# A change to a kernel

A Trainium2 kernel in Tile for eight cores. Each change is traced through the code before it is run; then its result is given, and at the end why.

## The inputs

From the reference program:

~~~python
kernel_name = 'mk_cond_resid_d4_seqx_r2_4bebe5'
~~~

The reference program's inputs, by name, type and shape, before any split over the cores:

~~~text
x: bfloat16 [32, 128, 2048]
cond_128: bfloat16 [32, 128]
fside_S_0: bfloat16 [128]
L0_cond_W0: bfloat16 [128, 128]
L0_cond_b0: bfloat16 [128]
L0_cond_W1: bfloat16 [128, 128]
L0_cond_b1: bfloat16 [128]
L0_cond_W2: bfloat16 [128, 8]
L0_cond_b2: bfloat16 [8]
L0_cond_weight: bfloat16 [8, 128, 128, 1]
L0_cond_bias_k: bfloat16 [8, 128]
L1_cond_weight: bfloat16 [128, 32, 9]
L1_cond_c_weight: bfloat16 [128, 128]
L2_cond_W0: bfloat16 [128, 128]
L2_cond_b0: bfloat16 [128]
L2_cond_W1: bfloat16 [128, 128]
L2_cond_b1: bfloat16 [128]
L2_cond_W2: bfloat16 [128, 8]
L2_cond_b2: bfloat16 [8]
L2_cond_weight: bfloat16 [8, 128, 128, 1]
L2_cond_bias_k: bfloat16 [8, 128]
L3_cond_W0: bfloat16 [128, 128]
L3_cond_b0: bfloat16 [128]
L3_cond_W1: bfloat16 [128, 128]
L3_cond_b1: bfloat16 [128]
L3_cond_W2: bfloat16 [128, 8]
L3_cond_b2: bfloat16 [8]
L3_cond_weight: bfloat16 [8, 128, 128, 1]
L3_cond_bias_k: bfloat16 [8, 128]
~~~

## The kernel

This version passes the check below. Lines that stand in the diff are not repeated here, as marked.

~~~python
from concourse import mybir, bass
from concourse.libnrt import PhysicalAddress, get_dma_mask_from_physical, logical_to_physical_core_id
from concourse.masks import make_identity
BF = mybir.dt.bfloat16
F32 = mybir.dt.float32
# ... lines 6 to 18 stand in the diff
        "cond_128": (("core_a", "core_b", "hbm"), None),
    }
# ... lines 21 to 257 stand in the diff
                    for i, (b, h0, n) in enumerate(ROUNDS):
                        nc.sync.dma_start(out=out[b][:, h0 : h0 + n], in_=mine[b][:, h0 : h0 + n])
                        cc.wait_inc(cc.sems[i], ENGINES_TO_RANK0, acquire=[recv[i][:]])
                        nc.sync.dma_start(out=outv[b][:, 1:8, h0 : h0 + n], in_=recv[i][:])
                else:
                    dst = logical_to_physical_core_id(arm.logical - rank, arm.node_id_4 & 1, trn_type="TRN2")
                    mask = get_dma_mask_from_physical(arm.pa.phys, dst)
                    assert bin(mask).count("1") == (16 if rank < 4 else 8), (rank, mask)
                    for i, (b, h0, n) in enumerate(ROUNDS):
                        cc.remote_dma(
                            recv[i][:, rank - 1, :], mine[b][:, h0 : h0 + n], remote_sem=cc.sems[i],
                            pid=PhysicalAddress.from_phys(dst).pnc, routing_id=arm.pa.rid, dma_engine_mask=mask,
                        )
~~~

## The check

Each version is built for the chip and then run in the instruction-level simulator with its race detector on. The run must end, and the outputs must be finite and agree with the reference within bounds. A version can fail by a data race, a semaphore race, a deadlock, NaN or inf, wrong values, a read of memory that it has not written, or a refusal by the build. The simulator fills memory that was never written with NaN and refuses most reads of bytes that still belong to an earlier tile. Tile gives a tile its slot at its first write; tiles of one tag take their slots in the order in which the code first writes them, while other ready work may be reordered; a deadlock over slots is found when the kernel is built.

## Change 1, to the kernel above

~~~diff
--- before.py
+++ after.py
@@ -6,13 +6,16 @@
 ACT = mybir.ActivationFunctionType
 ALU = mybir.AluOpType
 AX = mybir.AxisListType
+ET = mybir.EngineType
 NB = 4
 H = 2048
+X0 = 1040
 CH = [(0, 256), (256, 512), (768, 512), (1280, 512), (1792, 256)]
 ROUNDS = [(0, 0, 256), (0, 256, 512), (0, 768, 512), (0, 1280, 512), (0, 1792, 256),
           (1, 0, 768), (1, 768, 512), (1, 1280, 768),
           (2, 0, 1280), (2, 1280, 768), (3, 0, 1280), (3, 1280, 768)]
 ENGINES_TO_RANK0 = 3 * 16 + 4 * 8
+NETS = {0: "L0", 2: "L2", 3: "L3"}
 def input_shard_spec():
     return {
         "x": (("core_a", "core_b", "hbm"), None, None),
@@ -21,237 +24,340 @@
 def kernel(tc, ins, outs):
     nc = tc.nc
     x, out = ins["x"], outs[0]
+    V, S, T, G = nc.vector, nc.scalar, nc.tensor, nc.gpsimd
     with (
         tc.sbuf_pool(name="sbuf", bufs=1) as P,
         tc.sbuf_pool(name="work", bufs=3) as W,
         tc.psum_pool(name="pz", bufs=2) as PZ,
         tc.psum_pool(name="py", bufs=2) as PY,
-        nc.allow_non_contiguous_dma(reason="a transposed 4 x 128 load"),
+        nc.allow_non_contiguous_dma(reason="a transposed 4 x 128 load and columns"),
+        tc.manual_schedule(engines={ET.PE, ET.Activation, ET.DVE, ET.Pool, ET.SP}),
     ):
         recv = [P.tile([128, 7, n], BF, name=f"recv{i}") for i, (_, _, n) in enumerate(ROUNDS)]
         mine = [P.tile([128, H], BF, name=f"mine{b}") for b in range(NB)]
+        onesK = P.tile([128, 512], BF, name="onesK")
+        V.memset(onesK[:], 1.0 / 128)
+        dummy = P.tile([128, 1], BF, name="dummy")
+        S.activation(dummy[:], onesK[:, 0:1], ACT.Gelu)
+        xt = P.tile([128, NB, H + 2], BF, name="xt")
+        V.memset(xt[:, :, 0:1], 0.0)
+        V.memset(xt[:, :, H + 1 : H + 2], 0.0)
+        Z = P.tile([128, NB, 2, H + 8], BF, name="Z")
+        V.memset(Z[:, :, :, 0:4], 0.0)
+        V.memset(Z[:, :, :, H + 3 : H + 8], 0.0)
+        wd = P.tile([128, 10, 2, 32], BF, name="wd")
+        V.memset(wd[:, 9, :, :], 0.0)
+        E2 = P.tile([128, NB, 136], BF, name="E2")
+        V.memset(E2[:], 0.0)
+        def load(eng, name, shape, src):
+            t = P.tile(shape, BF, name=name)
+            eng.dma_start(out=t[:], in_=src)
+            return t
+        col = lambda k: ins[k][:].unsqueeze(1)
+        wview = lambda n: ins[f"{n}_cond_weight"][:, :, :, :].rearrange("k (h l) i one -> (k h) (l i one)", l=8)
+        bkview = lambda n: ins[f"{n}_cond_bias_k"][:, :].unsqueeze(1).broadcast_to([8, 16, 128])
+        w0, w1, w2, b0, b1, b2, wt, bk = ({} for _ in range(8))
+        def lw0(e, g): w0[g] = load(e, f"w0_{g}", [128, 128], ins[f"{NETS[g]}_cond_W0"][:, :])
+        def lw1(e, g): w1[g] = load(e, f"w1_{g}", [128, 128], ins[f"{NETS[g]}_cond_W1"][:, :])
+        def lw2(e, g): w2[g] = load(e, f"w2_{g}", [128, 8], ins[f"{NETS[g]}_cond_W2"][:, :])
+        def lb0(e, g): b0[g] = load(e, f"b0_{g}", [128, 1], col(f"{NETS[g]}_cond_b0"))
+        def lb1(e, g): b1[g] = load(e, f"b1_{g}", [128, 1], col(f"{NETS[g]}_cond_b1"))
+        def lb2(e, g): b2[g] = load(e, f"b2_{g}", [128, 8], ins[f"{NETS[g]}_cond_b2"][:].unsqueeze(0).broadcast_to([128, 8]))
+        def lwt(e, g): wt[g] = load(e, f"wt_{g}", [128, 1024], wview(NETS[g]))
+        def lbk(e, g): bk[g] = load(e, f"bk_{g}", [128, 128], bkview(NETS[g]))
+        Y = nc.sync
+        condT = load(Y, "condT", [128, NB], ins["cond_128"][:, :].rearrange("b d -> d b"))
+        lw0(Y, 0)
+        lw1(Y, 0)
+        lw2(Y, 0)
+        lwt(Y, 0)
+        wn = load(Y, "wn", [128, 288], ins["L1_cond_weight"][:, :, :].rearrange("o i t -> o (i t)"))
+        Y.dma_start(out=xt[:, 0, 1 : 1 + X0], in_=x[0][:, 0:X0])
+        lbk(Y, 0)
+        lw0(Y, 2)
+        lw0(Y, 3)
+        lw1(Y, 2)
+        lw1(Y, 3)
+        lwt(Y, 2)
+        lwt(Y, 3)
+        cwn = load(Y, "cwn", [128, 128], ins["L1_cond_c_weight"][:, :])
+        lbk(Y, 2)
+        lbk(Y, 3)
+        Y.dma_start(out=xt[:, 0, 1 + X0 : 1 + H], in_=x[0][:, X0:H])
+        Y.dma_start(out=xt[:, 1, 1 : 1 + H], in_=x[1])
+        Y.dma_start(out=xt[:, 2:4, 1 : 1 + H], in_=x[2:4, :, :].rearrange("b c h -> c b h"))
+        lb0(G, 0)
+        lb1(G, 0)
+        lb2(G, 0)
+        ident = P.tile([128, 128], BF, name="ident")
+        make_identity(nc, ident[:])
+        lb0(G, 2)
+        lb0(G, 3)
+        lw2(G, 2)
+        lw2(G, 3)
+        lb1(G, 2)
+        lb1(G, 3)
+        lb2(G, 2)
+        lb2(G, 3)
+        fs = load(G, "fs", [128, 1], col("fside_S_0"))
+        w2r, b2r = {}, {}
+        def prep(g):
+            w2r[g] = P.tile([128, 128], BF, name=f"w2r{g}")
+            V.tensor_copy(out=w2r[g][:].rearrange("p (k h) -> p k h", h=16), in_=w2[g][:].unsqueeze(2).broadcast_to([128, 8, 16]))
+            b2r[g] = P.tile([128, 128], BF, name=f"b2r{g}")
+            V.tensor_copy(out=b2r[g][:].rearrange("p (k h) -> p k h", h=16), in_=b2[g][:].unsqueeze(2).broadcast_to([128, 8, 16]))
+        def mm_h(ps, ws, nets, rhs):
+            for a, g in enumerate(nets):
+                r = condT[:] if rhs is None else rhs[:, a * NB : a * NB + NB]
+                T.matmul(ps[:, a * NB : a * NB + NB], lhsT=ws[g][:], rhs=r, start=True, stop=True)
+        def gelu(dst, ps, bs, nets):
+            for a, g in enumerate(nets):
+                s = slice(a * NB, a * NB + NB)
+                S.activation(dst[:, s], ps[:, s], ACT.Gelu, bias=bs[g][:])
+        def mm_lg(lg, nets, h2):
+            for a, g in enumerate(nets):
+                s = slice(a * NB, a * NB + NB)
+                T.matmul(lg[:, s, 0:8], lhsT=onesK[:, 0:128], rhs=b2[g][:].unsqueeze(1).broadcast_to([128, NB, 8]), start=True, stop=False)
+                for b in range(NB):
+                    c = a * NB + b
+                    T.matmul(lg[:, c, 0:8], lhsT=h2[:, c : c + 1].broadcast_to([128, 128]), rhs=w2[g][:], start=False, stop=b == NB - 1)
+                T.matmul(lg[:, s, 8], lhsT=b2r[g][:], rhs=onesK[:, 0:NB], start=True, stop=False)
+                T.matmul(lg[:, s, 8], lhsT=w2r[g][:], rhs=h2[:, s], start=False, stop=True)
+        def softmax_e(lg, n, tag):
+            mx = P.tile([128, n], F32, name=f"mx{tag}")
+            V.reduce_max(out=mx[:], in_=lg, axis=AX.X)
+            sh = P.tile([128, n, 9], F32, name=f"sh{tag}")
+            V.tensor_tensor(out=sh[:], in0=lg, in1=mx[:].unsqueeze(2).broadcast_to([128, n, 9]), op=ALU.subtract)
+            th = P.tile([128, n, 9], F32, name=f"th{tag}")
+            S.activation(th[:], sh[:], ACT.Tanh, scale=0.5)
+            dn = P.tile([128, n, 9], F32, name=f"dn{tag}")
+            V.tensor_scalar(out=dn[:], in0=th[:], scalar1=-1.0, scalar2=1.0, op0=ALU.mult, op1=ALU.add)
+            own = P.tile([128, n], F32, name=f"own{tag}")
+            V.reciprocal(out=own[:], in_=dn[:, :, 8])
+            return dn, own
+        def softmax_r(dn, n, tag):
+            rr = P.tile([128, n, 8], F32, name=f"rr{tag}")
+            V.reciprocal(out=rr[:], in_=dn[:, :, 0:8])
+            rs = P.tile([128, n], F32, name=f"rs{tag}")
+            V.reduce_sum(out=rs[:], in_=rr[:], axis=AX.X)
+            V.tensor_scalar(out=rs[:], in0=rs[:], scalar1=2.0, scalar2=-8.0, op0=ALU.mult, op1=ALU.add)
+            V.reciprocal(out=rs[:], in_=rs[:])
+            return rs
+        def spread(dst, own):
+            V.scalar_tensor_tensor(out=dst, in0=own.unsqueeze(2).broadcast_to([128, NB, 16]), scalar=-0.5,
+                                   in1=mask16[:].unsqueeze(1).broadcast_to([128, NB, 16]), op0=ALU.add, op1=ALU.mult)
+        sm = PZ.tile([128, 2, 512], F32, name="sm", tag="z")
+        for _ in range(5):
+            T.matmul(sm[:, 1, :], lhsT=onesK[:, 0:128], rhs=onesK[:], start=True, stop=True)
+        h1a = P.tile([128, NB], BF, name="h1a")
+        h2a = P.tile([128, NB], BF, name="h2a")
+        mm_h(sm[:, 0, 0:4], w0, [0], None)
+        gelu(h1a, sm[:, 0, 0:4], b0, [0])
+        mm_h(sm[:, 0, 4:8], w1, [0], h1a)
+        gelu(h2a, sm[:, 0, 4:8], b1, [0])
+        mask16 = P.tile([128, 16], BF, name="mask16")
+        mask64 = P.tile([128, 64], BF, name="mask64")
+        gm = P.tile([128, 2], F32, name="gm")
+        prep(0)
+        lga = sm[:, 0, 16:52].rearrange("p (b k) -> p b k", k=9)
+        mm_lg(lga, [0], h2a)
+        with nc.allow_low_precision(reason="sums of one 1 and zeros"):
+            V.tensor_reduce(out=mask16[:], in_=ident[:].rearrange("p (k j) -> p j k", j=16), axis=AX.X, op=ALU.add)
+            V.tensor_scalar(out=mask16[:], in0=mask16[:], scalar1=2.0, scalar2=None, op0=ALU.mult)
+        dna, owna = softmax_e(lga, NB, "a")
+        L0 = P.tile([128, NB, 16], BF, name="L0")
+        spread(L0[:], owna[:])
+        bkd = P.tile([128, 2, 2, 64], BF, name="bkd")
+        S.activation(bkd[:], bk[0][:].rearrange("p (q c) -> p q c", q=2).unsqueeze(2).broadcast_to([128, 2, 2, 64]), ACT.Copy)
+        rsa = softmax_r(dna, NB, "a")
+        ap0 = PY.tile([128, NB, 16, 8], F32, name="ap0", tag="y")
+        for l in range(8):
+            T.matmul(ap0[:, :, :, l], lhsT=wt[0][:, 128 * l : 128 * l + 128], rhs=L0[:], start=True, stop=True)
+        cp0 = sm[:, 0, 64:72].rearrange("p (q b) -> p q b", q=2)
+        for q in range(2):
+            T.matmul(cp0[:, q, :], lhsT=bkd[:, q, :, :].rearrange("p s c -> p (s c)"), rhs=L0[:, :, 0], start=True, stop=True)
+        BT = P.tile([128, NB, 128], BF, name="BT")
+        c0 = P.tile([128, 2, NB], F32, name="c0")
+        def make_bt(b):
+            V.scalar_tensor_tensor(out=BT[:, b, :], in0=ap0[:, b, :, :].rearrange("p h l -> p (h l)"), scalar=rsa[:, b : b + 1],
+                                   in1=ident[:], op0=ALU.mult, op1=ALU.add)
+        make_bt(0)
+        V.tensor_tensor(out=c0[:], in0=cp0, in1=rsa[:].unsqueeze(1).broadcast_to([128, 2, NB]), op=ALU.mult)
+        with nc.allow_low_precision(reason="sums of one 1 and zeros"):
+            V.tensor_reduce(out=mask64[:], in_=ident[:].rearrange("p (k j) -> p j k", j=64), axis=AX.X, op=ALU.add)
+        V.tensor_reduce(out=gm[:], in_=ident[:].rearrange("p (a g j) -> p g a j", g=2, j=32), axis=AX.XY, op=ALU.add)
+        wn3 = wn[:].rearrange("o (i t) -> o t i", t=9)
+        V.tensor_scalar(out=wd[:, 0:9, 0, :], in0=wn3, scalar1=gm[:, 0:1], scalar2=None, op0=ALU.mult)
+        S.activation(wd[:, 0:9, 1, :], wn3, ACT.Copy, scale=gm[:, 1:2])
+        w4 = wd[:, 4, :, :].rearrange("o g i -> o (g i)")
+        V.tensor_add(out=w4, in0=w4, in1=mask64[:])
+        STEPS = [(b, j) for b in range(NB) for j in range(len(CH))]
+        zps, yps, y1s, ops = {}, {}, {}, {}
+        def span(i):
+            b, j = STEPS[i]
+            h0, n = CH[j]
+            lo = 3 if j == 0 else h0 + 8
+            hi = H + 4 if j == len(CH) - 1 else h0 + n + 8
+            return b, j, h0, n, lo, hi
+        def s1(i):
+            if i >= len(STEPS):
+                return
+            b, j, h0, n, lo, hi = span(i)
+            zp = zps[i] = PZ.tile([128, 2, 512], F32, name="zp", tag="z")
+            for q in range(2):
+                for s in range(2):
+                    T.matmul(zp[64 * s : 64 * s + 64, q, 0 : hi - lo], lhsT=BT[:, b, 64 * q : 64 * q + 64],
+                             rhs=xt[:, b, lo - 3 + s : hi - 3 + s], start=True, stop=True)
+        def addb(eng, dst, src, bias):
+            if eng is S:
+                S.activation(dst, src, ACT.Identity, bias=bias)
+            else:
+                V.tensor_scalar(out=dst, in0=src, scalar1=bias, scalar2=None, op0=ALU.add)
+        def zev(i, engs):
+            if i >= len(STEPS):
+                return
+            b, j, h0, n, lo, hi = span(i)
+            zp = zps[i]
+            m = hi - lo
+            a = 1 if j == 0 else 0
+            e = 1 if j == len(CH) - 1 else 0
+            for q in range(2):
+                addb(engs[q], Z[:, b, q, lo + a : hi - e], zp[:, q, a : m - e], c0[:, q, b : b + 1])
+            for q in range(2):
+                if a:
+                    addb(engs[1], Z[64:128, b, q, lo : lo + 1], zp[64:128, q, 0:1], c0[64:128, q, b : b + 1])
+                if e:
+                    addb(engs[1], Z[0:64, b, q, hi - 1 : hi], zp[0:64, q, m - 1 : m], c0[0:64, q, b : b + 1])
+        def conv(i):
+            b, j, h0, n, lo, hi = span(i)
+            yp = yps[i] = PY.tile([128, 512], F32, name="yp", tag="y")
+            for p in range(5):
+                for q in range(2):
+                    T.matmul(yp[64 * q : 64 * q + 64, 0:n], lhsT=cw[:, p, 64 * q : 64 * q + 64],
+                             rhs=Z[:, b, q, h0 + 2 * p : h0 + 2 * p + n], start=(p == 0), stop=(p == 4))
+        def halves(engs, n):
+            return [(engs[0], 0, n)] if len(engs) == 1 else [(engs[0], 0, n // 2), (engs[1], n // 2, n)]
+        def y1ev(i, engs):
+            b, j, h0, n, lo, hi = span(i)
+            y1 = y1s[i] = W.tile([128, 512], BF, name="y1")
+            for e, u, v in halves(engs, n):
+                addb(e, y1[:, u:v], yps[i][:, u:v], cb[:, b : b + 1])
+        def s3(i):
+            if i < 0:
+                return
+            b, j, h0, n, lo, hi = span(i)
+            op = ops[i] = PY.tile([128, 512], F32, name="op", tag="o")
+            for q in range(2):
+                T.matmul(op[64 * q : 64 * q + 64, 0:n], lhsT=MT[:, b, 64 * q : 64 * q + 64], rhs=y1s[i][:, 0:n], start=True, stop=True)
+        def oev(i, engs):
+            if i < 0:
+                return
+            b, j, h0, n, lo, hi = span(i)
+            for e, u, v in halves(engs, n):
+                addb(e, mine[b][:, h0 + u : h0 + v], ops[i][:, u:v], d[:, b : b + 1])
+        s1(0)
+        zev(0, (S, V))
+        tp = PY.tile([128, 5, 128], BF, name="tp", tag="y")
+        for p in range(5):
+            T.transpose(tp[:, p, :], wd[:, 2 * p : 2 * p + 2, :, :].rearrange("o s g i -> o (s g i)"), ident[:])
+        cw = P.tile([128, 6, 128], BF, name="cw")
+        V.tensor_copy(out=cw[:, 0:2, :], in_=tp[:, 0:2, :])
+        S.activation(cw[:, 2:5, :], tp[:, 2:5, :], ACT.Copy)
+        h1b = P.tile([128, 2 * NB], BF, name="h1b")
+        h2b = P.tile([128, 2 * NB], BF, name="h2b")
+        mm_h(sm[:, 1, 0:8], w0, [2, 3], None)
+        gelu(h1b, sm[:, 1, 0:8], b0, [2, 3])
+        conv(0)
+        mm_h(sm[:, 1, 8:16], w1, [2, 3], h1b)
+        gelu(h2b, sm[:, 1, 8:16], b1, [2, 3])
+        prep(2)
+        prep(3)
+        tq = PY.tile([128, 128], BF, name="tq", tag="o")
+        T.transpose(tq[:], cwn[:], ident[:])
+        V.tensor_copy(out=cw[:, 5, :], in_=tq[:])
+        lgb = sm[:, 1, 16:88].rearrange("p (b k) -> p b k", k=9)
+        mm_lg(lgb, [2, 3], h2b)
+        dnb, ownb = softmax_e(lgb, 2 * NB, "b")
+        spread(E2[:, :, 7:135].rearrange("p b (j e) -> p b j e", e=8)[:, :, :, 0], ownb[:, 0:NB])
+        L3 = P.tile([128, NB, 16], BF, name="L3")
+        spread(L3[:], ownb[:, NB : 2 * NB])
+        rsb = softmax_r(dnb, 2 * NB, "b")
+        cbp = sm[:, 0, 80:84]
+        T.matmul(cbp, lhsT=cw[:, 5, :], rhs=condT[:], start=True, stop=True)
+        cb = P.tile([128, NB], F32, name="cb")
+        V.tensor_tensor(out=cb[:], in0=cbp, in1=fs[:].broadcast_to([128, NB]), op=ALU.add)
+        y1ev(0, (S, V))
+        A2 = P.tile([128, NB, 128], BF, name="A2")
+        A3T = P.tile([128, NB, 128], BF, name="A3T")
+        MT = P.tile([128, NB, 128], BF, name="MT")
+        q1 = PY.tile([128, 512], F32, name="q1", tag="o")
+        q2 = PY.tile([128, NB, 16, 8], F32, name="q2", tag="o")
+        def agg2(dst, b):
+            for l in range(8):
+                T.matmul(dst, lhsT=E2[:, b, 7 - l : 135 - l], rhs=wt[2][:, 128 * l : 128 * l + 128], start=(l == 0), stop=(l == 7))
+        def ev_a(dst, src, r):
+            V.scalar_tensor_tensor(out=dst, in0=src, scalar=rsb[:, r : r + 1], in1=ident[:], op0=ALU.mult, op1=ALU.add)
+        agg2(q1[:, 0:128], 0)
+        ev_a(A2[:, 0, :], q1[:, 0:128], 0)
+        for l in range(8):
+            T.matmul(q2[:, :, :, l], lhsT=wt[3][:, 128 * l : 128 * l + 128], rhs=L3[:], start=True, stop=True)
+        a3v = lambda b: q2[:, b, :, :].rearrange("p h l -> p (h l)")
+        ev_a(A3T[:, 0, :], a3v(0), NB)
+        T.matmul(q1[:, 128:256], lhsT=A2[:, 0, :], rhs=A3T[:, 0, :], start=True, stop=True)
+        S.activation(MT[:, 0, :], q1[:, 128:256], ACT.Copy)
+        T.matmul(q1[:, 256:260], lhsT=bk[2][:], rhs=E2[:, :, 7], start=True, stop=True)
+        a2 = P.tile([128, NB], BF, name="a2")
+        V.tensor_tensor(out=a2[:], in0=q1[:, 256:260], in1=rsb[:, 0:NB], op=ALU.mult)
+        T.matmul(q1[:, 260:264], lhsT=bk[3][:], rhs=L3[:, :, 0], start=True, stop=True)
+        a3 = P.tile([128, NB], F32, name="a3")
+        V.tensor_tensor(out=a3[:], in0=q1[:, 260:264], in1=rsb[:, NB : 2 * NB], op=ALU.mult)
+        d = P.tile([128, NB], F32, name="d")
+        def make_d(b):
+            T.matmul(q1[:, 264 + b : 265 + b], lhsT=A3T[:, b, :], rhs=a2[:, b : b + 1], start=True, stop=True)
+            V.tensor_tensor(out=d[:, b : b + 1], in0=q1[:, 264 + b : 265 + b], in1=a3[:, b : b + 1], op=ALU.add)
+        make_d(0)
+        s1(1)
+        zev(1, (S, V))
+        for b in range(1, NB):
+            ev_a(A3T[:, b, :], a3v(b), NB + b)
+        for b in range(1, NB):
+            make_d(b)
+        s3(0)
+        oev(0, (S, V))
+        for b in range(1, NB):
+            make_bt(b)
+        s1(2)
+        zev(2, (S, S))
+        conv(1)
+        y1ev(1, (V,))
+        s3(1)
+        oev(1, (V,))
+        for i in range(2, len(STEPS)):
+            conv(i)
+            y1ev(i, (V,))
+            if i == 2:
+                q3 = PY.tile([128, NB, 128], F32, name="q3", tag="o")
+                for b in range(1, NB):
+                    agg2(q3[:, b, :], b)
+                for b in range(1, NB):
+                    ev_a(A2[:, b, :], q3[:, b, :], b)
+            if i == 3:
+                q4 = PY.tile([128, NB, 128], F32, name="q4", tag="o")
+                for b in range(1, NB):
+                    T.matmul(q4[:, b, :], lhsT=A2[:, b, :], rhs=A3T[:, b, :], start=True, stop=True)
+                S.activation(MT[:, 1:NB, :], q4[:, 1:NB, :], ACT.Copy)
+            if i > 2:
+                s3(i - 1)
+                oev(i - 1, (V,))
+            s1(i + 1)
+            zev(i + 1, (S, S))
+        s3(len(STEPS) - 1)
+        oev(len(STEPS) - 1, (S, V))
+        outv = out[:, :, :].rearrange("(r b) p n -> b p r n", b=NB)
         with tc.collective(
             replica_groups=[list(range(8))], shared_outs=[t[:] for t in recv], sems=len(ROUNDS)
         ) as cc:
-            def load(eng, name, shape, src, dtype=BF):
-                t = P.tile(shape, dtype, name=name)
-                eng.dma_start(out=t[:], in_=src)
-                return t
-            row = lambda k: ins[k][:].unsqueeze(0)
-            wview = lambda k: ins[k][:, :, :, :].rearrange("k (h l) i one -> (k h) (l i one)", l=8)
-            bkview = lambda k: ins[k][:, :].unsqueeze(1).broadcast_to([8, 16, 128])
-            w0, w1, w2, b0, b1, b2, wt, bk = ({} for _ in range(8))
-            condT = load(nc.scalar, "condT", [128, NB], ins["cond_128"][:, :].rearrange("b d -> d b"))
-            w0[0] = load(nc.sync, "w0_0", [128, 128], ins["L0_cond_W0"][:, :])
-            b0[0] = load(nc.scalar, "b0_0", [1, 128], row("L0_cond_b0"))
-            w1[0] = load(nc.sync, "w1_0", [128, 128], ins["L0_cond_W1"][:, :])
-            b1[0] = load(nc.scalar, "b1_0", [1, 128], row("L0_cond_b1"))
-            wt[0] = load(nc.sync, "wt_0", [128, 1024], wview("L0_cond_weight"))
-            w2[0] = load(nc.gpsimd, "w2_0", [128, 8], ins["L0_cond_W2"][:, :])
-            b2[0] = load(nc.gpsimd, "b2_0", [1, 8], row("L0_cond_b2"))
-            wn = load(nc.sync, "wn", [128, 288], ins["L1_cond_weight"][:, :, :].rearrange("o i t -> o (i t)"))
-            xt = [P.tile([128, H + 2], BF, name=f"x{b}") for b in range(NB)]
-            nc.sync.dma_start(out=xt[0][:, 1:1025], in_=x[0][:, 0:1024])
-            nc.sync.dma_start(out=xt[0][:, 1025:2049], in_=x[0][:, 1024:2048])
-            bk[0] = load(nc.gpsimd, "bk_0", [128, 128], bkview("L0_cond_bias_k"))
-            cwn = load(nc.gpsimd, "cwn", [128, 128], ins["L1_cond_c_weight"][:, :])
-            fs = load(nc.gpsimd, "fs", [1, 128], row("fside_S_0"))
-            for g, n in ((2, "L2"), (3, "L3")):
-                w0[g] = load(nc.sync, f"w0_{g}", [128, 128], ins[f"{n}_cond_W0"][:, :])
-                b0[g] = load(nc.gpsimd, f"b0_{g}", [1, 128], row(f"{n}_cond_b0"))
-                w1[g] = load(nc.sync, f"w1_{g}", [128, 128], ins[f"{n}_cond_W1"][:, :])
-                b1[g] = load(nc.gpsimd, f"b1_{g}", [1, 128], row(f"{n}_cond_b1"))
-                w2[g] = load(nc.gpsimd, f"w2_{g}", [128, 8], ins[f"{n}_cond_W2"][:, :])
-                b2[g] = load(nc.gpsimd, f"b2_{g}", [1, 8], row(f"{n}_cond_b2"))
-                wt[g] = load(nc.sync, f"wt_{g}", [128, 1024], wview(f"{n}_cond_weight"))
-                bk[g] = load(nc.gpsimd, f"bk_{g}", [128, 128], bkview(f"{n}_cond_bias_k"))
-            for b in range(1, NB):
-                nc.sync.dma_start(out=xt[b][:, 1 : H + 1], in_=x[b])
-            ones = P.tile([1, 128], BF, name="ones")
-            nc.vector.memset(ones[:], 1.0)
-            ident = P.tile([128, 128], BF, name="ident")
-            make_identity(nc, ident[:])
-            mask16 = P.tile([128, 16], BF, name="mask16")
-            mask64 = P.tile([128, 64], BF, name="mask64")
-            with nc.allow_low_precision(reason="sums of one 1 and zeros"):
-                nc.vector.tensor_reduce(out=mask16[:], in_=ident[:].rearrange("p (k j) -> p j k", j=16), axis=AX.X, op=ALU.add)
-                nc.vector.tensor_reduce(out=mask64[:], in_=ident[:].rearrange("p (k j) -> p j k", j=64), axis=AX.X, op=ALU.add)
-            Z = [P.tile([128, 2, H + 8], BF, name=f"z{b}") for b in range(NB)]
-            for b in range(NB):
-                nc.gpsimd.memset(xt[b][:, 0:1], 0.0)
-                nc.gpsimd.memset(xt[b][:, H + 1 : H + 2], 0.0)
-                nc.gpsimd.memset(Z[b][:, :, 0:4], 0.0)
-                nc.gpsimd.memset(Z[b][:, :, H + 3 : H + 8], 0.0)
-            E2 = P.tile([128, NB, 136], BF, name="E2")
-            nc.gpsimd.memset(E2[:], 0.0)
-            wd = P.tile([128, 5, 2, 2, 32], BF, name="wd")
-            nc.gpsimd.memset(wd[:], 0.0)
-            wn3 = wn[:].rearrange("o (i t) -> o t i", t=9)
-            for g in range(4):
-                r = slice(32 * g, 32 * g + 32)
-                nc.gpsimd.tensor_copy(
-                    out=wd[r, 0:4, :, g % 2, :], in_=wn3[r, 0:8, :].rearrange("o (p s) i -> o p s i", s=2))
-                nc.gpsimd.tensor_copy(out=wd[r, 4, 0, g % 2, :], in_=wn3[r, 8, :])
-            nc.gpsimd.tensor_add(
-                out=wd[:, 2, 0, :, :].rearrange("o g i -> o (g i)"),
-                in0=wd[:, 2, 0, :, :].rearrange("o g i -> o (g i)"), in1=mask64[:])
-            w2r, b2r = {}, {}
-            for g in (0, 2, 3):
-                w2r[g] = P.tile([128, 128], BF, name=f"w2r{g}")
-                nc.gpsimd.tensor_copy(out=w2r[g][:].rearrange("p (k h) -> p k h", h=16),
-                                      in_=w2[g][:].unsqueeze(2).broadcast_to([128, 8, 16]))
-                b2r[g] = P.tile([1, 128], BF, name=f"b2r{g}")
-                nc.gpsimd.tensor_copy(out=b2r[g][:].rearrange("p (k h) -> p k h", h=16),
-                                      in_=b2[g][:].unsqueeze(2).broadcast_to([1, 8, 16]))
-            bkd = P.tile([128, 2, 2, 64], BF, name="bkd")
-            nc.gpsimd.tensor_copy(out=bkd[:], in_=bk[0][:].rearrange("p (q c) -> p q c", q=2).unsqueeze(2).broadcast_to([128, 2, 2, 64]))
-            def routing(nets, tag):
-                G = len(nets)
-                hp = PZ.tile([128, G * NB], F32, name=f"hp{tag}", tag="z")
-                for a, g in enumerate(nets):
-                    s = slice(a * NB, a * NB + NB)
-                    nc.tensor.matmul(hp[:, s], lhsT=w0[g][:], rhs=condT[:], start=True, stop=False)
-                    nc.tensor.matmul(hp[:, s], lhsT=b0[g][:], rhs=ones[:, 0:NB], start=False, stop=True)
-                h1 = P.tile([128, G * NB], BF, name=f"h1{tag}")
-                nc.scalar.activation(h1[:], hp[:], ACT.Gelu)
-                hq = PZ.tile([128, G * NB], F32, name=f"hq{tag}", tag="z")
-                for a, g in enumerate(nets):
-                    s = slice(a * NB, a * NB + NB)
-                    nc.tensor.matmul(hq[:, s], lhsT=w1[g][:], rhs=h1[:, s], start=True, stop=False)
-                    nc.tensor.matmul(hq[:, s], lhsT=b1[g][:], rhs=ones[:, 0:NB], start=False, stop=True)
-                h2 = P.tile([128, G * NB], BF, name=f"h2{tag}")
-                nc.scalar.activation(h2[:], hq[:], ACT.Gelu)
-                lg = PZ.tile([128, G * NB, 9], F32, name=f"lg{tag}", tag="z")
-                for a, g in enumerate(nets):
-                    s = slice(a * NB, a * NB + NB)
-                    for b in range(NB):
-                        c = a * NB + b
-                        nc.tensor.matmul(lg[:, c, 0:8], lhsT=ones[:], rhs=b2[g][:], start=True, stop=False)
-                        nc.tensor.matmul(lg[:, c, 0:8], lhsT=h2[:, c : c + 1].broadcast_to([128, 128]), rhs=w2[g][:],
-                                         start=False, stop=True)
-                    nc.tensor.matmul(lg[:, s, 8], lhsT=b2r[g][:], rhs=ones[:, 0:NB], start=True, stop=False)
-                    nc.tensor.matmul(lg[:, s, 8], lhsT=w2r[g][:], rhs=h2[:, s], start=False, stop=True)
-                mx = P.tile([128, G * NB], F32, name=f"mx{tag}")
-                nc.vector.reduce_max(out=mx[:], in_=lg[:], axis=AX.X)
-                sh = P.tile([128, G * NB, 9], F32, name=f"sh{tag}")
-                nc.vector.tensor_tensor(out=sh[:], in0=lg[:], in1=mx[:].unsqueeze(2).broadcast_to([128, G * NB, 9]), op=ALU.subtract)
-                th = P.tile([128, G * NB, 9], F32, name=f"th{tag}")
-                nc.scalar.activation(th[:], sh[:], ACT.Tanh, scale=0.5)
-                dn = P.tile([128, G * NB, 9], F32, name=f"dn{tag}")
-                nc.vector.tensor_scalar(out=dn[:], in0=th[:], scalar1=-1.0, scalar2=1.0, op0=ALU.mult, op1=ALU.add)
-                nc.vector.reciprocal(out=dn[:], in_=dn[:])
-                ex = P.tile([128, G * NB, 9], F32, name=f"ex{tag}")
-                nc.vector.scalar_tensor_tensor(out=ex[:], in0=th[:], scalar=1.0, in1=dn[:], op0=ALU.add, op1=ALU.mult)
-                rs = P.tile([128, G * NB], F32, name=f"rs{tag}")
-                nc.vector.reduce_sum(out=rs[:], in_=ex[:, :, 0:8], axis=AX.X)
-                nc.vector.reciprocal(out=rs[:], in_=rs[:])
-                return ex, rs
-            def spread(dst, att):
-                nc.vector.tensor_tensor(
-                    out=dst, in0=mask16[:].unsqueeze(1).broadcast_to([128, NB, 16]),
-                    in1=att.unsqueeze(2).broadcast_to([128, NB, 16]), op=ALU.mult)
-            ex0, rs0 = routing([0], "a")
-            L0 = P.tile([128, NB, 16], BF, name="L0")
-            spread(L0[:], ex0[:, :, 8])
-            ap0 = PY.tile([128, NB, 16, 8], F32, name="ap0", tag="y")
-            for l in range(8):
-                nc.tensor.matmul(ap0[:, :, :, l], lhsT=wt[0][:, 128 * l : 128 * l + 128], rhs=L0[:], start=True, stop=True)
-            cp0 = PY.tile([128, 2, NB], F32, name="cp0", tag="o")
-            for q in range(2):
-                nc.tensor.matmul(cp0[:, q, :], lhsT=bkd[:, q, :, :].rearrange("p s c -> p (s c)"),
-                                 rhs=L0[:, :, 0], start=True, stop=True)
-            BT = [P.tile([128, 128], BF, name=f"BT{b}") for b in range(NB)]
-            c0 = P.tile([128, 2, NB], F32, name="c0")
-            def make_bt(b):
-                nc.vector.scalar_tensor_tensor(
-                    out=BT[b][:], in0=ap0[:, b, :, :].rearrange("p h l -> p (h l)"), scalar=rs0[:, b : b + 1], in1=ident[:],
-                    op0=ALU.mult, op1=ALU.add)
-            make_bt(0)
-            nc.vector.tensor_tensor(out=c0[:], in0=cp0[:], in1=rs0[:].unsqueeze(1).broadcast_to([128, 2, NB]), op=ALU.mult)
-            for b in range(1, NB):
-                make_bt(b)
-            tp = PZ.tile([128, 6, 128], BF, name="tp", tag="z")
-            for p in range(5):
-                nc.tensor.transpose(tp[:, p, :], wd[:, p, :, :, :].rearrange("o s g i -> o (s g i)"), ident[:])
-            nc.tensor.transpose(tp[:, 5, :], cwn[:], ident[:])
-            cw = P.tile([128, 6, 128], BF, name="cw")
-            nc.vector.tensor_copy(out=cw[:], in_=tp[:])
-            cbp = PY.tile([128, NB], F32, name="cbp", tag="o")
-            nc.tensor.matmul(cbp[:], lhsT=cw[:, 5, :], rhs=condT[:], start=True, stop=False)
-            nc.tensor.matmul(cbp[:], lhsT=fs[:], rhs=ones[:, 0:NB], start=False, stop=True)
-            cb = P.tile([128, NB], F32, name="cb")
-            nc.vector.tensor_copy(out=cb[:], in_=cbp[:])
-            ex2, rs2 = routing([2, 3], "b")
-            at = P.tile([128, 2, NB], F32, name="at")
-            nc.vector.tensor_tensor(out=at[:].rearrange("p a b -> p (a b)"), in0=ex2[:, :, 8], in1=rs2[:], op=ALU.mult)
-            spread(E2[:, :, 7:135].rearrange("p b (j e) -> p b j e", e=8)[:, :, :, 0], at[:, 0, :])
-            L3 = P.tile([128, NB, 16], BF, name="L3")
-            spread(L3[:], at[:, 1, :])
-            ap2 = PY.tile([128, NB, 128], F32, name="ap2", tag="y")
-            ap3 = PY.tile([128, NB, 16, 8], F32, name="ap3", tag="o")
-            for b in range(NB):
-                for l in range(8):
-                    nc.tensor.matmul(ap2[:, b, :], lhsT=E2[:, b, 7 - l : 135 - l], rhs=wt[2][:, 128 * l : 128 * l + 128],
-                                     start=(l == 0), stop=(l == 7))
-            for l in range(8):
-                nc.tensor.matmul(ap3[:, :, :, l], lhsT=wt[3][:, 128 * l : 128 * l + 128], rhs=L3[:], start=True, stop=True)
-            identb = ident[:].unsqueeze(1).broadcast_to([128, NB, 128])
-            A2 = P.tile([128, NB, 128], BF, name="A2")
-            nc.vector.tensor_tensor(out=A2[:], in0=ap2[:], in1=identb, op=ALU.add)
-            A3T = P.tile([128, NB, 128], BF, name="A3T")
-            nc.vector.tensor_tensor(out=A3T[:], in0=ap3[:].rearrange("p b h l -> p b (h l)"), in1=identb, op=ALU.add)
-            mp = PY.tile([128, NB, 128], F32, name="mp", tag="y")
-            for b in range(NB):
-                nc.tensor.matmul(mp[:, b, :], lhsT=A2[:, b, :], rhs=A3T[:, b, :], start=True, stop=True)
-            MT = P.tile([128, NB, 128], BF, name="MT")
-            nc.vector.tensor_copy(out=MT[:], in_=mp[:])
-            a2p = PY.tile([128, NB], F32, name="a2p", tag="o")
-            nc.tensor.matmul(a2p[:], lhsT=bk[2][:], rhs=E2[:, :, 7], start=True, stop=True)
-            a2 = P.tile([128, NB], BF, name="a2")
-            nc.vector.tensor_copy(out=a2[:], in_=a2p[:])
-            dp = PY.tile([128, NB], F32, name="dp", tag="o")
-            nc.tensor.matmul(dp[:], lhsT=bk[3][:], rhs=L3[:, :, 0], start=True, stop=False)
-            for b in range(NB):
-                nc.tensor.matmul(dp[:, b : b + 1], lhsT=A3T[:, b, :], rhs=a2[:, b : b + 1], start=False, stop=(b == NB - 1))
-            d = P.tile([128, NB], F32, name="d")
-            nc.vector.tensor_copy(out=d[:], in_=dp[:])
-            for b in range(NB):
-                for j, (h0, n) in enumerate(CH):
-                    lo = 3 if j == 0 else h0 + 8
-                    hi = H + 4 if j == len(CH) - 1 else h0 + n + 8
-                    m = hi - lo
-                    zp = PZ.tile([128, 2, 512], F32, name="zp", tag="z")
-                    for q in range(2):
-                        for s in range(2):
-                            nc.tensor.matmul(zp[64 * s : 64 * s + 64, q, 0:m], lhsT=BT[b][:, 64 * q : 64 * q + 64],
-                                             rhs=xt[b][:, lo - 3 + s : hi - 3 + s], start=True, stop=True)
-                    for q in range(2):
-                        bias = c0[:, q, b : b + 1]
-                        if j == 0:
-                            nc.scalar.activation(Z[b][0:64, q, lo + 1 : hi], zp[0:64, q, 1:m], ACT.Identity, bias=bias[0:64])
-                            nc.vector.tensor_scalar(out=Z[b][64:128, q, lo:hi], in0=zp[64:128, q, 0:m], scalar1=bias[64:128],
-                                                    scalar2=None, op0=ALU.add)
-                        elif j == len(CH) - 1:
-                            nc.scalar.activation(Z[b][0:64, q, lo:hi], zp[0:64, q, 0:m], ACT.Identity, bias=bias[0:64])
-                            nc.vector.tensor_scalar(out=Z[b][64:128, q, lo : hi - 1], in0=zp[64:128, q, 0 : m - 1], scalar1=bias[64:128],
-                                                    scalar2=None, op0=ALU.add)
-                        else:
-                            nc.scalar.activation(Z[b][:, q, lo:hi], zp[:, q, 0:m], ACT.Identity, bias=bias)
-                    yp = PY.tile([128, 512], F32, name="yp", tag="y")
-                    for p in range(5):
-                        for q in range(2):
-                            nc.tensor.matmul(yp[64 * q : 64 * q + 64, 0:n], lhsT=cw[:, p, 64 * q : 64 * q + 64],
-                                             rhs=Z[b][:, q, h0 + 2 * p : h0 + 2 * p + n], start=(p == 0), stop=(p == 4))
-                    y1 = W.tile([128, 512], BF, name="y1")
-                    nc.vector.tensor_scalar(out=y1[:, 0:n], in0=yp[:, 0:n], scalar1=cb[:, b : b + 1], scalar2=None, op0=ALU.add)
-                    op = PY.tile([128, 512], F32, name="op", tag="o")
-                    for q in range(2):
-                        nc.tensor.matmul(op[64 * q : 64 * q + 64, 0:n], lhsT=MT[:, b, 64 * q : 64 * q + 64], rhs=y1[:, 0:n],
-                                         start=True, stop=True)
-                    nc.vector.tensor_scalar(out=mine[b][:, h0 : h0 + n], in0=op[:, 0:n], scalar1=d[:, b : b + 1], scalar2=None,
-                                            op0=ALU.add)
-            outv = out[:, :, :].rearrange("(r b) p n -> b p r n", b=NB)
-            for arm in tc.SwitchCoreId([mybir.EngineType.Pool, mybir.EngineType.SP], n=512):
+            for arm in tc.SwitchCoreId([ET.Pool, ET.SP], n=512):
                 rank = arm.logical % 8
                 if rank == 0:
                     cc.wait_entry_barrier(synchronizes=[recv[0][:]])
~~~

### Trace

1. The diff, in order.
 - Header: adds `ET`, `X0 = 1040`, `NETS`.
 - Pools unchanged (PZ tag z, PY tags y and o, W). `tc.manual_schedule` is added for five engines.
 - Memsets and loads: bias rows become `[128, 1]` columns or `[128, 8]` broadcasts. The four x tiles, and the four Z tiles, each become one tile. Loads sit on SP and Pool.
 - Softmax: `ex` is replaced by `own` and `rr`. `sm` (z) holds all small PSUM results.
 - `wd` is built by masks `gm`. `BT` becomes one tile.
 - Chunk loop: software-pipelined helpers `s1, zev, conv, y1ev, s3, oev`.
 - Nets 2 and 3: `q1`..`q4` (o), scaling moved after aggregation.
 - Collective: opened after the compute; its body changes only in `ET` names.

2. Space. PSUM: `sm` and `zp` are `[128, 2, 512]` fp32, 2 banks, times 2 slots = 4 banks. Tags y and o take 2 banks each, total 8. That fits exactly.
 SBUF bytes per partition: `recv` 7×8192×2 = 114688, `mine` 16384, `xt` 16416 padded, `Z` 32896: 180384. Weights `w0`, `w1`, `wt`, `bk`, `wn`, `cwn`, `ident`: 9536. `onesK`, `wd`, `E2`: 3392. `w2r`/`b2r`, `bkd`, `BT`, `A2`/`A3T`/`MT`, `cw`, `L0`/`L3`: 7936. Softmax arrays 1728, `y1` 3072, small tiles about 1152. Sum about 207200. The Trainium skill's SBUF page gives about 208 KiB usable, 212992. It fits.

3. Does the new softmax compute the old one? `dn = 1 - th`, and the old `ex = (1+th)/(1-th) = 2/dn - 1`. `spread` forms `(own - 0.5) * mask16`, with `mask16` doubled before its first use: `2*own - 1`. `rs = 2*sum(rr) - 8` is the sum of eight `ex`, then inverted. `E2` and `L3` are now unscaled; `ev_a` multiplies by `rsb[:, b]` or `rsb[:, NB + b]`, and `a2`, `a3` by the same columns. The logits 0:8 are alike on every partition, so scaling at the output partition is equivalent up to rounding.

4. Biases. `lhsT=onesK[:, 0:128]` holds 1/128, exact in bf16, over 128 equal rows of `b2`: the sum is `b2`. `b2r` against `onesK[:, 0:NB]` gives the same at column 8. Gelu receives `bias=b0[g][:]`, a bf16 `[128, 1]` column. Is that legal on ScalarE? Its page allows per-partition pointer operands for bias and states no fp32-only limit; the builder's own check is not shown, so a little risk remains.

5. Written bits in `sm`. In `mm_lg` the first matmul starts columns 0:8 of four batches, four matmuls accumulate into them, and only then does column 8 start, clearing the bank's bits but not its data. The first group is already complete. Net 3 starts after net 2 ends. The `q1` and `q3` groups are likewise finished before the next start. No partial sum is lost.

6. `wd`: `gm[p, g]` sums `ident` over a and j, so it is 1 where `(p//32) % 2 == g`, as the old `g % 2` placement. Taps 0..8 are written for both g by V and S; tap 9 is memset. `w4` is tap 4, formerly `p=2, s=0`. The five transposes read pairs 2p, 2p+1, all written. `cw[:, 5, :]` comes from `tq`, before `cbp` uses it.

7. Z edges. j=0: lo=3, hi=264, m=261; all partitions take columns 4:264, and partitions 64:128 also column 3. Partitions 0:64 keep zero there. j=1: 264:776, m=512. j=4: lo=1800, hi=2052, m=252; all take 1800:2051, partitions 0:64 also 2051. These are the former ranges. `conv(0)` at p=4 reads 8:264, inside chunk 0; the last chunk at p=4 reads 1800:2056, its tail zeroed by the memset. `xt` reads end at 2050, and both pads are memset.

8. Can S and V meet in one bank? `zev(0, (S, V))` puts q=0 on S and q=1 on V, separate banks, but the edge with `engs[1]` lets V read bank q=0. `y1ev(0, (S, V))`, `oev` and the two `tp` copies also share banks. The Trainium skill's PSUM page says even read against read collides in one bank and quadrant. Tile serializes any same-bank pair of engines within one tensor, so these are ordered; `manual_schedule` as printed names engines, with no removal of dependencies shown.

9. Tag y under fixed order: `ap0`, `tp`, then `yp(0)`. `ap0` is still needed by `make_bt(1..3)`, which V runs after `y1ev(0)`. Does `yp(0)` wait on `ap0`? If slots strictly rotated, conv(0) would wait for V, and V for conv(0). Slots come from a free pool, however: `tp` is released after its V and S copies, both written before `conv(0)`, so `yp(0)` takes that slot. `yp(1)` follows `make_bt(3)`, with both slots free by then.

10. Tag z: `sm`, `zp(0)`, then `zp(1)`. The last use of `sm` is `cb`'s read of `cbp`, before `s1(1)`. Tag o: `tq` ends at its copy, then `q1` and `q2` hold the two slots. All reads of both, the last being `ev_a(A3T)` and `make_d`, precede `s3(0)`. At i=2 `q3` follows `oev(0)`; at i=3 `q4` follows `oev(1)`; then `op(2)` follows `q3`'s readers. Three `y1` slots suffice: `y1(3)` is written after `s3(0)`. Last trip: `s1(20)` and `zev(20)` return, and `s3(19)` comes after the loop. `s3(1)` is issued before the loop and is not repeated, since i=2 skips it.

11. Names and first reads. `cw`, `cb`, `MT`, `d` are bound before the first `conv`, `y1ev`, `s3`, `oev`. `MT[:, 1:NB]` is written at i=3; batch 1 first needs it for step 5. `BT` 1..3 precede `s1(2)`. `q3[:, 0]` and `q4[:, 0]` are unwritten, but every read starts at 1.

12. Operands. Each V instruction has at most one PSUM tensor; Pool touches no PSUM. The output sends still read `mine` through tracked tiles, and the barrier and semaphore lines are unchanged.

13. No certain fault was found. The riskiest new access is `yp(0)` while `ap0` lives, closed by `tp`'s release into the free pool; next are the bf16 bias column and the shared-bank reads. The forecast is a pass.

Verdict before the run: it passes the check (chance of passing: 72 in 100).

### Result

The version passed the check.

## Why change 1 passed

A near version deadlocked:

~~~text
concourse.bass_interp.DeadlockException: Deadlock detected!
Tile yp_291 (needed by I-292, InstMatmult from kernel.py::232) is waiting for a slot of tag 'y' of pool 'py' (bufs=2); all of that tag's slots are held by ap0_247, tp_276.
If the tiles on a line above must be live at the same time, raise bufs= for their tag or give some of them another tag.
Core 0, ins I-293, InstMatmult from kernel.py::232 deadlocked waiting for instruction I-292, InstMatmult from kernel.py::232 to start in instruction I-293
Core 0, ins I-294, InstMatmult from kernel.py::232 deadlocked waiting for instruction I-292, InstMatmult from kernel.py::232 to start in instruction I-294
[cut]
~~~

From that version to this one (the hunks that bear on the fault; 3 others are left out):

~~~diff
--- before.py
+++ after.py
@@ -254,5 +258,5 @@
         s1(0)
         zev(0, (S, V))
-        tp = PY.tile([128, 6, 128], BF, name="tp", tag="y")
+        tp = PY.tile([128, 5, 128], BF, name="tp", tag="y")
         for p in range(5):
             T.transpose(tp[:, p, :], wd[:, 2 * p : 2 * p + 2, :, :].rearrange("o s g i -> o (s g i)"), ident[:])
@@ -269,18 +273,18 @@
         prep(2)
         prep(3)
-        T.transpose(tp[:, 5, :], cwn[:], ident[:])
-        V.tensor_copy(out=cw[:, 5, :], in_=tp[:, 5, :])
+        tq = PY.tile([128, 128], BF, name="tq", tag="o")
+        T.transpose(tq[:], cwn[:], ident[:])
+        V.tensor_copy(out=cw[:, 5, :], in_=tq[:])
         lgb = sm[:, 1, 16:88].rearrange("p (b k) -> p b k", k=9)
         mm_lg(lgb, [2, 3], h2b)
-        exb = softmax_e(lgb, 2 * NB, "b")
-        spread(E2[:, :, 7:135].rearrange("p b (j e) -> p b j e", e=8)[:, :, :, 0], exb[:, 0:NB, 8])
+        dnb, ownb = softmax_e(lgb, 2 * NB, "b")
+        spread(E2[:, :, 7:135].rearrange("p b (j e) -> p b j e", e=8)[:, :, :, 0], ownb[:, 0:NB])
         L3 = P.tile([128, NB, 16], BF, name="L3")
-        spread(L3[:], exb[:, NB : 2 * NB, 8])
-        rsb = softmax_r(exb, 2 * NB, "b")
+        spread(L3[:], ownb[:, NB : 2 * NB])
+        rsb = softmax_r(dnb, 2 * NB, "b")
         cbp = sm[:, 0, 80:84]
         T.matmul(cbp, lhsT=cw[:, 5, :], rhs=condT[:], start=True, stop=True)
         cb = P.tile([128, NB], F32, name="cb")
-        V.tensor_scalar(out=cb[:], in0=cbp, scalar1=fs[:], scalar2=None, op0=ALU.add) if False else V.tensor_tensor(
-            out=cb[:], in0=cbp, in1=fs[:].broadcast_to([128, NB]), op=ALU.add)
+        V.tensor_tensor(out=cb[:], in0=cbp, in1=fs[:].broadcast_to([128, NB]), op=ALU.add)
         y1ev(0, (S, V))
         A2 = P.tile([128, NB, 128], BF, name="A2")
~~~

The easiest place to break was tag `y` at `yp(0)`. Its `bufs=2` slots are taken by `ap0` and `tp`, and `ap0` stays live until `make_bt(1..3)`, which V runs after `y1ev(0, (S, V))`, itself a reader of `yp(0)`. So `yp(0)` can only take the slot of `tp`.

Here `tp` is `[128, 5, 128]`: its last readers are the two copies into `cw[:, 0:2, :]` and `cw[:, 2:5, :]`, both written before `conv(0)`. The sixth transpose has its own tile, `tq = PY.tile([128, 128], BF, name="tq", tag="o")`, and tag o has no earlier holder.

The near version kept `T.transpose(tp[:, 5, :], cwn[:], ident[:])` and `V.tensor_copy(out=cw[:, 5, :], in_=tp[:, 5, :])` after `prep(3)`, hence after `conv(0)`. TensorE would reach that transpose only behind the matmuls of `conv(0)`, which wait for a slot. The message says just that: `yp_291` waits on tag 'y', "held by ap0_247, tp_276". The rule, a slot is freed only after its tile's last access, comes from the message and the Tile description. The softmax rewrite in the same diff does not touch tag `y`.

The trace in hindsight. The forecast was right. Step 9 decided it: it found `ap0` still live and closed on `tp`'s copies standing before `conv(0)`. Step 7 holds at "all take 1800:2051": `lo` = 1792 + 8 = 1800 and `hi` = 2052, and `engs[0]`/`engs[1]` write `lo + a : hi - e` = 1800:2051, so that count holds; its "conv(0) at p=4 reads 8:264" also holds, as 0 + 8 to 8 + 256. Step 10 is right that `tq` ends at its copy, so `q1` and `q2` find both slots of tag o. Step 1 is false at "`sm` (z) holds all small PSUM results": the products for `a2`, `a3` and `d` are in columns 256 to 267 of `q1`, under tag o, as step 10 treats them. The pass settles step 4's doubt on the bf16 bias column for the build, and step 8's on same-bank access under `manual_schedule` for the simulator; the chip is not run.

To carry over. When a fixed engine order is imposed on tiles that share a two-slot PSUM tag, check for each new tile that comes once both slots are taken that some slot holder's last access stands before it on every engine, counting late reuses of a tile such as one extra transpose.
